# A change to a kernel

A Trainium2 kernel in Tile for eight cores. Each change is traced through the code before it is run; then its result is given, and at the end why.

## The inputs

From the reference program:

~~~python
kernel_name = 'mk_decoder_preln_d1_seqx_r4_966d47'
~~~

The reference program's inputs, by name, type and shape, before any split over the cores:

~~~text
x: bfloat16 [16, 256, 256]
ctx_768: bfloat16 [16, 77, 192]
L0_attn_w_qkv: bfloat16 [256, 768]
L0_attn_b_qkv: bfloat16 [768]
L0_attn_w_proj: bfloat16 [256, 256]
L0_attn_b_proj: bfloat16 [256]
L0_attn_bias_table: bfloat16 [225, 16]
L0_xattn_Wq: bfloat16 [256, 1024]
L0_xattn_Wk: bfloat16 [192, 1024]
L0_xattn_Wv: bfloat16 [192, 1024]
L0_xattn_Wo: bfloat16 [1024, 256]
L0_xattn_bo: bfloat16 [256]
L0_ffn_router_w: bfloat16 [256, 8]
L0_ffn_router_b: bfloat16 [8]
L0_ffn_w1: bfloat16 [8, 256, 2048]
L0_ffn_b1: bfloat16 [8, 2048]
L0_ffn_w2: bfloat16 [8, 1024, 256]
L0_ffn_b2: bfloat16 [8, 256]
~~~

## The kernel

This version passes the check below. Lines that stand in the diff are not repeated here, as marked.

~~~python
import numpy as np
import ml_dtypes
from concourse import mybir
import concourse.bass as bass
BF = mybir.dt.bfloat16
F32 = mybir.dt.float32
AF = mybir.ActivationFunctionType
ALU = mybir.AluOpType
AX = mybir.AxisListType
CORES = ("core_a", "core_b", "hbm")
def input_shard_spec():
    return {"x": (CORES, None, None), "ctx_768": (CORES, None, None)}
def _consts():
    p = np.arange(128)
    blocks, at, n = [], {}, 0
    def put(name, a):
        nonlocal n
        a = a.reshape(128, -1)
        at[name] = (n, a.shape[1])
        n += a.shape[1]
        blocks.append(a)
    put("ident", np.eye(128))
    put("ones", np.ones((128, 128)))
    qm = (np.arange(8)[None, :] == p[:, None] // 16).astype(float)
# ... lines 25 to 100 stand in the diff
            nc.sync.dma_start(out=w1[:, e], in_=wrow(ins["L0_ffn_w1"][e]))
# ... lines 102 to 201 stand in the diff
                nc.tensor.matmul(p[:, n * 256:(n + 1) * 256], lhsT=ones_row, rhs=brow[:, 0], start=False, stop=True)
# ... lines 203 to 264 stand in the diff
                while j < len(grp):
                    n, h0 = grp[j]
# ... lines 267 to 368 stand in the diff
            inc = cc.remote_dma_broadcast_einops(every[:], mine[:], remote_sem=recv, repeat="R p f -> S p R f")
            cc.wait_inc(recv, inc, acquire=[every[:]])
        out = outs[0]
        ev = every[:].rearrange("p r (b n d) -> p r b n d", b=2, n=2)
        ov = out.rearrange("(r b) t d -> t r b d", b=2)
        for b in range(2):
            nc.sync.dma_start(out=ov[4:132, :, b], in_=ev[:, :, b, 0])
            nc.scalar.dma_start(out=ov[132:256, :, b], in_=ev[0:124, :, b, 1])
            nc.sync.dma_start(out=ov[0:4, :, b], in_=ev[124:128, :, b, 1])
~~~

## The check

Each version is built for the chip and then run in the instruction-level simulator with its race detector on. The run must end, and the outputs must be finite and agree with the reference within bounds. A version can fail by a data race, a semaphore race, a deadlock, NaN or inf, wrong values, a read of memory that it has not written, or a refusal by the build. The simulator fills memory that was never written with NaN and refuses most reads of bytes that still belong to an earlier tile. Tile gives a tile its slot at its first write; tiles of one tag take their slots in the order in which the code first writes them, while other ready work may be reordered; a deadlock over slots is found when the kernel is built.

## Change 1, to the kernel above

~~~diff
--- before.py
+++ after.py
@@ -25,76 +25,89 @@
     put("qmask", np.repeat(qm[:, :, None], 8, 2))
     wm = (np.arange(16)[None, :] == p[:, None] // 8).astype(float)
     put("wmask", np.repeat(wm[:, :, None], 8, 2))
-    sel = np.zeros((128, 16, 77))
+    put("tri", (p[:, None] < p[None, :]).astype(float))
+    put("rev", np.broadcast_to(8.0 - np.arange(8), (128, 4, 8)))
+    bsel = np.zeros((128, 16, 77))
     for h in range(16):
-        sel[h, h, :] = -1.0
-    put("nsel", sel)
-    return np.concatenate(blocks, 1), at
+        bsel[h, h, :] = -1.0
+    put("nsel", bsel)
+    msk = np.zeros((128, 8, 16, 8), np.float32)
+    for i in range(8):
+        for j in range(8):
+            msk[7 + i - j, j, :, i] = 1.0
+    return np.concatenate(blocks, 1), at, msk[0:15].reshape(15, -1)
 def kernel(tc, ins, outs):
+    from contextlib import ExitStack
+    from concourse import dve_ops
     nc = tc.nc
     x = ins["x"]
-    carr, cat = _consts()
-    cdram = nc.inline_tensor(carr.astype(ml_dtypes.bfloat16), name="constb")
+    bf = ml_dtypes.bfloat16
+    carr, cat, bmask = _consts()
+    cdram = nc.inline_tensor(carr.astype(bf), name="constb")
     idram = nc.inline_tensor(np.eye(128).astype(np.float32), name="identf")
+    mdram = nc.inline_tensor(bmask.astype(bf), name="bmask")
+    iodram = nc.inline_tensor(np.broadcast_to(np.arange(512), (128, 512)).astype(np.float16), name="iota")
     wrow = lambda ap: ap.rearrange("(k p) f -> p k f", p=128)
-    from contextlib import ExitStack
-    with tc.sbuf_pool(name="w", bufs=1) as wp, tc.psum_pool(name="ps", bufs=8) as pp, ExitStack() as es:
-        tpc = tc.sbuf_pool(name="tmp", bufs=1)
-        tp = tpc.__enter__()
-        def ps32(shape):
-            t = pp.tile([128, 512], F32, tag="ps", name="ps")
-            return t
-        def ps16():
-            return pp.tile([128, 1024], BF, tag="ps", name="psb")
-        xt = wp.tile([128, 4, 256], BF, name="xt")
-        for b in range(2):
-            nc.sync.dma_start(out=xt[:, 2 * b], in_=x[b, 4:132, :])
-            nc.sync.dma_start(out=xt[0:124, 2 * b + 1], in_=x[b, 132:256, :])
-            nc.sync.dma_start(out=xt[124:128, 2 * b + 1], in_=x[b, 0:4, :])
+    flat = lambda ap: ap.rearrange("p a b -> p (a b)")
+    with tc.sbuf_pool(name="w", bufs=1) as wp, tc.psum_pool(name="ps", bufs=1) as pp, ExitStack() as es:
+        ap_ = es.enter_context(tc.sbuf_pool(name="a", bufs=1))
+        def ps32(b):
+            return pp.tile([128, 512], F32, tag=f"ps{b}", name="ps", bufs=4)
+        def ps16(b):
+            return pp.tile([128, 1024], BF, tag=f"ps{b}", name="psb", bufs=4)
+        nc.scalar.preload_act_table_set("natural_log_exp_and_others")
+        xt = ap_.tile([128, 2, 2, 256], BF, name="xt")
+        xv = x.rearrange("b t d -> t b d")
+        nc.sync.dma_start(out=xt[:, :, 0], in_=xv[4:132])
+        nc.scalar.dma_start(out=xt[0:124, :, 1], in_=xv[132:256])
+        nc.sync.dma_start(out=xt[124:128, :, 1], in_=xv[0:4])
         cb = wp.tile([128, carr.shape[1]], BF, name="cb")
         nc.scalar.dma_start(out=cb[:], in_=cdram[:])
         C = lambda k: cb[:, cat[k][0]:cat[k][0] + cat[k][1]]
         ident = C("ident")
         ones_row = C("ones")[0:1, :]
-        wqkv = wp.tile([128, 2, 768], BF, name="wqkv")
+        wqkv = ap_.tile([128, 2, 768], BF, name="wqkv")
         nc.sync.dma_start(out=wqkv[:], in_=wrow(ins["L0_attn_w_qkv"]))
-        rows = tp.tile([128, 128], BF, name="rows")
-        nc.vector.memset(rows[:], 0.0)
+        rows = ap_.tile([128, 128], BF, name="rows")
+        nc.vector.memset(rows[:].bitcast(F32), 0.0)
         nc.scalar.dma_start(out=rows[0:6, :], in_=ins["L0_attn_b_qkv"].rearrange("(c f) -> c f", f=128))
-        brow = wp.tile([1, 4, 256], BF, name="brow")
+        brow = ap_.tile([1, 4, 256], BF, name="brow")
         nc.scalar.dma_start(out=brow[:, 0], in_=ins["L0_attn_b_qkv"][512:768].unsqueeze(0))
         nc.scalar.dma_start(out=brow[:, 1], in_=ins["L0_attn_b_proj"][:].unsqueeze(0))
         nc.scalar.dma_start(out=brow[:, 2], in_=ins["L0_xattn_bo"][:].unsqueeze(0))
-        rb = wp.tile([1, 8], BF, name="rb")
-        nc.scalar.dma_start(out=rb[:], in_=ins["L0_ffn_router_b"][:].unsqueeze(0))
-        tab = ins["L0_attn_bias_table"]
-        biasr = wp.tile([128, 8], BF, name="biasr")
-        src = tab[105:120, :]
-        for i in range(8):
-            pass
-        b16 = tp.tile([15, 16], BF, name="b16")
-        nc.scalar.dma_start(out=b16[:], in_=src)
-        ctxn = tp.tile([77, 2, 192], BF, name="ctxn")
-        nc.scalar.dma_start(out=ctxn[:], in_=ins["ctx_768"].rearrange("b t d -> t b d"))
-        wproj = wp.tile([128, 2, 256], BF, name="wproj")
-        nc.scalar.dma_start(out=wproj[:], in_=wrow(ins["L0_attn_w_proj"]))
-        wk = tp.tile([128, 2, 1024], BF, name="wk")
-        wv = tp.tile([128, 2, 1024], BF, name="wv")
+        b16 = ap_.tile([15, 16], BF, name="b16")
+        nc.sync.dma_start(out=b16[:], in_=ins["L0_attn_bias_table"][105:120, :])
+        mt = ap_.tile([15, 8, 16, 8], BF, name="mt")
+        nc.sync.dma_start(out=mt[:].rearrange("p a b c -> p (a b c)"), in_=mdram[:])
+        ctxn = ap_.tile([77, 2, 192], BF, name="ctxn")
+        nc.sync.dma_start(out=ctxn[:], in_=ins["ctx_768"].rearrange("b t d -> t b d"))
+        wk = ap_.tile([128, 2, 1024], BF, name="wk")
+        wv = ap_.tile([128, 2, 1024], BF, name="wv")
         for t, k in ((wk, "L0_xattn_Wk"), (wv, "L0_xattn_Wv")):
             nc.sync.dma_start(out=t[:, 0], in_=ins[k][0:128, :])
             nc.sync.dma_start(out=t[0:64, 1], in_=ins[k][128:192, :])
-        wq = wp.tile([128, 2, 1024], BF, name="wq")
+        wproj = ap_.tile([128, 2, 256], BF, name="wproj")
+        nc.sync.dma_start(out=wproj[:], in_=wrow(ins["L0_attn_w_proj"]))
+        wq = ap_.tile([128, 2, 1024], BF, name="wq")
         nc.sync.dma_start(out=wq[:], in_=wrow(ins["L0_xattn_Wq"]))
-        wo = wp.tile([128, 8, 256], BF, name="wo")
+        wo = ap_.tile([128, 8, 256], BF, name="wo")
         nc.sync.dma_start(out=wo[:], in_=wrow(ins["L0_xattn_Wo"]))
+        rb = wp.tile([1, 8], BF, name="rb")
+        nc.sync.dma_start(out=rb[:], in_=ins["L0_ffn_router_b"][:].unsqueeze(0))
         rw = wp.tile([128, 2, 8], BF, name="rw")
-        nc.scalar.dma_start(out=rw[:], in_=wrow(ins["L0_ffn_router_w"]))
+        nc.sync.dma_start(out=rw[:], in_=wrow(ins["L0_ffn_router_w"]))
         identf = wp.tile([128, 128], F32, name="identf")
-        nc.scalar.dma_start(out=identf[:], in_=idram[:])
-        b1n = tp.tile([128, 128], BF, name="b1n")
-        nc.scalar.dma_start(out=b1n[:], in_=ins["L0_ffn_b1"][:].rearrange("e (c f) -> (e c) f", f=128))
-        b2r = wp.tile([8, 256], BF, name="b2r")
-        nc.scalar.dma_start(out=b2r[:], in_=ins["L0_ffn_b2"][:])
+        nc.sync.dma_start(out=identf[:], in_=idram[:])
+        b1n = ap_.tile([128, 128], BF, name="b1n")
+        nc.sync.dma_start(out=b1n[:], in_=ins["L0_ffn_b1"][:].rearrange("e (c f) -> (e c) f", f=128))
+        b1r = wp.tile([128, 1024], BF, name="b1r")
+        nc.gpsimd.memset(b1r[:].bitcast(F32), 0.0)
+        nc.sync.dma_start(out=b1r[0:8], in_=ins["L0_ffn_b1"][:, 0:1024])
+        b2n = ap_.tile([16, 128], BF, name="b2n")
+        nc.sync.dma_start(out=b2n[:], in_=ins["L0_ffn_b2"][:].rearrange("e (c f) -> (e c) f", f=128))
+        es8 = wp.tile([128, 8, 512], BF, name="es8")
+        iota = wp.tile([128, 512], mybir.dt.float16, name="iota")
+        nc.sync.dma_start(out=iota[:], in_=iodram[:])
         w1 = wp.tile([128, 8, 2, 2048], BF, name="w1")
         w2 = wp.tile([128, 8, 8, 256], BF, name="w2")
         for e in range(8):
@@ -102,100 +115,120 @@
             nc.sync.dma_start(out=w2[:, e], in_=wrow(ins["L0_ffn_w2"][e]))
         epsc = wp.tile([128, 1], F32, name="epsc")
         nc.vector.memset(epsc[:], 1e-5)
-        pb = ps16()
-        nc.tensor.transpose(pb[:, 0:128], rows[:], ident)
-        nc.tensor.transpose(pb[:, 128:256], b1n[:], ident)
-        bqk = wp.tile([128, 6], F32, name="bqk")
-        nc.vector.tensor_copy(bqk[:], pb[:, 0:6])
+        vpad = [ap_.tile([128, 2, 2, 1152], BF, name=f"vpad{b}") for b in range(2)]
+        mpad = [ap_.tile([128, 2, 128], BF, name=f"mpad{b}") for b in range(2)]
+        kflat = ap_.tile([128, 16 * 2 * 77], BF, name="kpad")
+        kpad = kflat[:].rearrange("p (h b t) -> p h b t", h=16, b=2)
+        v1 = ap_.tile([77, 2, 16, 65], BF, name="v1")
+        z = lambda t, pat: nc.gpsimd.memset(t[:].rearrange(pat).bitcast(F32), 0.0)
+        z(vpad[0], "p a b c -> p (a b c)")
+        z(vpad[1], "p a b c -> p (a b c)")
+        nc.gpsimd.memset(kflat[:].bitcast(F32), 0.0)
+        nc.gpsimd.memset(v1[:].rearrange("p a b c -> p (a b) c")[:, :, 64:65], 1.0)
+        z(mpad[0], "p a b -> p (a b)")
+        z(mpad[1], "p a b -> p (a b)")
+        nc.gpsimd.tensor_copy(es8[:], ident[:, 0:8].unsqueeze(2).to_broadcast([128, 8, 512]))
+        x1 = wp.tile([128, 4, 256], F32, name="x1")
+        h3b = wp.tile([128, 4, 256], BF, name="h3b")
+        MG = wp.tile([128, 4, 2, 8], BF, name="MG")
+        bqk = ap_.tile([128, 6], F32, name="bqk")
         b1t = wp.tile([128, 8, 16], F32, name="b1t")
-        nc.vector.tensor_copy(b1t[:].rearrange("p a b -> p (a b)"), pb[:, 128:256])
-        rsel = np.zeros((15, 8, 8, 128), np.float32)
-        bm = wp.tile([128, 8], F32, name="bm")
-        msk = np.zeros((15, 8, 16, 8), np.float32)
-        for i in range(8):
+        b2t = wp.tile([128, 16], F32, name="b2t")
+        bm = ap_.tile([128, 8], F32, name="bm")
+        rwf = wp.tile([128, 2, 8], F32, name="rwf")
+        def setup_q():
+            pb = ps16(0)
+            nc.tensor.transpose(pb[:, 0:128], rows[:], ident)
+            nc.vector.tensor_scalar(bqk[:, 0:2], pb[:, 0:2], 0.25, None, ALU.mult)
+            nc.vector.tensor_copy(bqk[:, 2:4], pb[:, 2:4])
+        def setup_bias():
+            mb = ap_.tile([15, 8, 16, 8], BF, name="mb")
+            nc.vector.tensor_tensor(mb[:], mt[:], b16[:].unsqueeze(1).unsqueeze(3).to_broadcast([15, 8, 16, 8]), ALU.mult)
+            pbm = ps32(1)
             for j in range(8):
-                msk[7 + i - j, j, :, i] = 1.0
-        mdram = nc.inline_tensor(msk.reshape(15, -1).astype(ml_dtypes.bfloat16), name="bmask")
-        mt = tp.tile([15, 8, 16, 8], BF, name="mt")
-        nc.scalar.dma_start(out=mt[:].rearrange("p a b c -> p (a b c)"), in_=mdram[:])
-        mb = tp.tile([15, 8, 16, 8], BF, name="mb")
-        for j in range(8):
-            nc.vector.tensor_tensor(mb[:, j], mt[:, j], b16[:].unsqueeze(2).to_broadcast([15, 16, 8]), ALU.mult)
-        pbm = ps32(None)
-        for j in range(8):
-            nc.tensor.matmul(pbm[:, j:j + 1], lhsT=mb[:, j].rearrange("p a b -> p (a b)"), rhs=C("ones")[0:15, 0:1], start=True, stop=True)
-        nc.vector.tensor_copy(bm[:], pbm[:, 0:8])
-        ctxT = tp.tile([128, 2, 2, 77], BF, name="ctxT")
-        pc = ps16()
-        for b in range(2):
-            nc.tensor.transpose(pc[:, b * 128:b * 128 + 77], ctxn[:, b, 0:128], ident[0:77, 0:77])
-            nc.tensor.transpose(pc[0:64, 256 + b * 128:256 + b * 128 + 77], ctxn[:, b, 128:192], ident[0:77, 0:77])
-        for b in range(2):
-            nc.vector.tensor_copy(ctxT[:, 0, b], pc[:, b * 128:b * 128 + 77])
-            nc.vector.tensor_copy(ctxT[0:64, 1, b], pc[0:64, 256 + b * 128:256 + b * 128 + 77])
-        kpad = wp.tile([128, 16, 2, 77], BF, name="kpad")
-        nc.gpsimd.memset(kpad[:], 0.0)
-        v1 = wp.tile([77, 2, 16, 65], BF, name="v1")
-        nc.gpsimd.memset(v1[:], 1.0)
-        for c in range(8):
-            pk = ps32(None)
-            for k in range(2):
-                kk = 128 if k == 0 else 64
-                nc.tensor.matmul(pk[:, 0:154], lhsT=wk[0:kk, k, c * 128:(c + 1) * 128], rhs=ctxT[0:kk, k].rearrange("p b t -> p (b t)"), start=(k == 0), stop=(k == 1))
-            for s in range(2):
-                sl = slice(64 * s, 64 * s + 64)
-                nc.scalar.copy(kpad[sl, 2 * c + s].rearrange("p b t -> p (b t)"), pk[sl, 0:154])
-        for b in range(2):
-            for hf in range(2):
-                pv = ps32(None)
-                for k in range(2):
-                    kk = 128 if k == 0 else 64
-                    nc.tensor.matmul(pv[0:77, :], lhsT=ctxT[0:kk, k, b], rhs=wv[0:kk, k, hf * 512:(hf + 1) * 512], start=(k == 0), stop=(k == 1))
-                nc.scalar.copy(v1[:, b, hf * 8:hf * 8 + 8, 0:64], pv[0:77, :].rearrange("p (h d) -> p h d", d=64))
-        tpc.__exit__(None, None, None)
-        sp = es.enter_context(tc.sbuf_pool(name="s", bufs=1, reuse_waits="tile"))
-        def layernorm(src, dst, n, tagp):
-            st = sp.tile([128, n, 6], F32, name=f"st{tagp}", bufs=2)
-            mv = sp.tile([128, n, 2], F32, name=f"mv{tagp}", bufs=2)
-            rs = sp.tile([128, n], F32, name=f"rs{tagp}", bufs=2)
-            for i in range(n):
+                nc.tensor.matmul(pbm[:, j:j + 1], lhsT=mb[:, j].rearrange("p a b -> p (a b)"), rhs=C("ones")[0:15, 0:1], start=True, stop=True)
+            nc.vector.tensor_copy(bm[:], pbm[:, 0:8])
+        ctxT = ap_.tile([128, 2, 2, 77], BF, name="ctxT")
+        def setup_kv():
+            pc = ps16(0)
+            for b in range(2):
+                nc.tensor.transpose(pc[:, b * 128:b * 128 + 77], ctxn[:, b, 0:128], ident[0:77, 0:77])
+                nc.tensor.transpose(pc[0:64, 256 + b * 128:256 + b * 128 + 77], ctxn[:, b, 128:192], ident[0:77, 0:77])
+            nc.scalar.copy(ctxT[:, 0], pc[:, 0:256].rearrange("p (b t) -> p b t", b=2)[:, :, 0:77])
+            nc.scalar.copy(ctxT[0:64, 1], pc[0:64, 256:512].rearrange("p (b t) -> p b t", b=2)[:, :, 0:77])
+            yield
+            for c3 in range(0, 8, 3):
+                cs = range(c3, min(8, c3 + 3))
+                pk = ps32(1)
+                for i, c in enumerate(cs):
+                    for k in range(2):
+                        kk = 128 if k == 0 else 64
+                        nc.tensor.matmul(pk[:, i * 154:(i + 1) * 154], lhsT=wk[0:kk, k, c * 128:(c + 1) * 128], rhs=flat(ctxT[0:kk, k]), start=(k == 0), stop=(k == 1))
+                n = len(cs)
+                for s in range(2):
+                    sl = slice(64 * s, 64 * s + 64)
+                    nc.scalar.copy(kpad[sl].rearrange("p (c s) b t -> p c s (b t)", s=2)[:, c3:c3 + n, s], pk[sl, 0:154 * n].rearrange("p (c f) -> p c f", f=154))
+                yield
+            for b in range(2):
+                for hf in range(2):
+                    pv = ps32(0)
+                    for k in range(2):
+                        kk = 128 if k == 0 else 64
+                        nc.tensor.matmul(pv[0:77, :], lhsT=ctxT[0:kk, k, b], rhs=wv[0:kk, k, hf * 512:(hf + 1) * 512], start=(k == 0), stop=(k == 1))
+                    nc.scalar.copy(v1[:, b, hf * 8:hf * 8 + 8, 0:64], pv[0:77, :].rearrange("p (h d) -> p h d", d=64))
+                    yield
+            pb = ps16(0)
+            nc.tensor.transpose(pb[:, 128:256], b1n[:], ident)
+            nc.tensor.transpose(pb[:, 256:272], b2n[:], ident[0:16, 0:16])
+            nc.scalar.copy(flat(b1t[:]), pb[:, 128:256])
+            nc.scalar.copy(b2t[:], pb[:, 256:272])
+            nc.scalar.copy(rwf[:], rw[:])
+            yield
+        sp = ap_
+        def layernorm(b, src, dst):
+            st = sp.tile([128, 2, 6], F32, name=f"st{b}", bufs=2)
+            mv = sp.tile([128, 2, 2], F32, name=f"mv{b}", bufs=2)
+            rs = sp.tile([128, 2], F32, name=f"rs{b}", bufs=2)
+            for i in range(2):
                 nc.vector.bn_stats(st[:, i], src[i])
                 nc.vector.bn_aggr(mv[:, i], st[:, i])
             nc.scalar.activation(rs[:], mv[:, :, 1], AF.Ln, bias=epsc[:], scale=1.0)
             nc.scalar.activation(rs[:], rs[:], AF.Exp, scale=-0.5)
-            for i in range(n):
+            for i in range(2):
                 nc.vector.tensor_scalar(dst[i], src[i], mv[:, i, 0:1], rs[:, i:i + 1], ALU.subtract, ALU.mult)
-        def to_T(h, name):
-            p = ps16()
+        def to_T(b, h):
+            p = ps16(b)
             for k in range(2):
                 for n in range(2):
                     nc.tensor.transpose(p[:, k * 256 + n * 128:k * 256 + n * 128 + 128], h[:, n, k * 128:(k + 1) * 128], ident)
-            hT = sp.tile([128, 2, 256], BF, name=name, bufs=2)
-            nc.vector.tensor_copy(hT[:].rearrange("p a b -> p (a b)"), p[:, 0:512])
+            hT = sp.tile([128, 2, 256], BF, name=f"hT{b}", bufs=1)
+            nc.scalar.copy(flat(hT[:]), p[:, 0:512])
             return hT
-        x1 = wp.tile([128, 4, 256], F32, name="x1")
-        x2 = x1
-        vpad = [wp.tile([128, 2, 2, 1152], BF, name=f"vpad{b}") for b in range(2)]
-        mpad = [wp.tile([128, 2, 128], BF, name=f"mpad{b}") for b in range(2)]
-        for b in range(2):
-            nc.gpsimd.memset(vpad[b][:], 0.0)
-            nc.gpsimd.memset(mpad[b][:], 0.0)
-        def attn(b):
-            h = sp.tile([128, 2, 256], BF, name="h1", bufs=2)
-            layernorm([xt[:, 2 * b + n] for n in range(2)], [h[:, n] for n in range(2)], 2, "a")
-            hT = to_T(h, "hT1")
+        def stream(b):
+            h = sp.tile([128, 2, 256], BF, name=f"h{b}", bufs=1)
+            layernorm(b, [xt[:, b, n] for n in range(2)], [h[:, n] for n in range(2)])
+            yield
+            hT = to_T(b, h)
+            if b == 0:
+                setup_q()
+            yield
             qk = []
             for t in range(2):
-                p = ps32(None)
+                p = ps32(b)
                 for c in range(2):
                     for k in range(2):
                         nc.tensor.matmul(p[:, c * 256:(c + 1) * 256], lhsT=wqkv[:, k, t * 256 + c * 128:t * 256 + c * 128 + 128], rhs=hT[:, k], start=(k == 0), stop=(k == 1))
-                o = sp.tile([128, 2, 256], BF, name=f"qk{t}", bufs=2)
+                o = sp.tile([128, 2, 256], BF, name=f"qk{t}{b}", bufs=1)
                 for c in range(2):
-                    nc.vector.tensor_scalar(o[:, c], p[:, c * 256:(c + 1) * 256], bqk[:, 2 * t + c:2 * t + c + 1], 0.25 if t == 0 else 1.0, ALU.add, ALU.mult)
+                    nc.scalar.activation(o[:, c], p[:, c * 256:(c + 1) * 256], AF.Identity, bias=bqk[:, 2 * t + c:2 * t + c + 1], scale=0.25 if t == 0 else 1.0)
                 qk.append(o)
             qT, kT = qk
-            p = ps32(None)
+            yield
+            qe = sp.tile([128, 64, 8, 8], BF, name=f"qe{b}", tag=f"big{b}", bufs=1)
+            for c in range(2):
+                nc.vector.tensor_tensor(qe[:, c * 32:c * 32 + 32], qT[:, c].rearrange("p (w i) -> p w i", i=8).unsqueeze(2).to_broadcast([128, 32, 8, 8]),
+                                        C("qmask").rearrange("p (h i) -> p h i", i=8).unsqueeze(1).to_broadcast([128, 32, 8, 8]), ALU.mult)
+            p = ps32(b)
             for n in range(2):
                 for k in range(2):
                     nc.tensor.matmul(p[:, n * 256:(n + 1) * 256], lhsT=hT[:, k, n * 128:(n + 1) * 128], rhs=wqkv[:, k, 512:768], start=(k == 0), stop=False)
@@ -203,62 +236,70 @@
             vdst = vpad[b][:].rearrange("p n c (a r) -> p (n c) a r", r=144)[:, :, :, 0:16]
             for n in range(2):
                 nc.scalar.copy(vdst[:, 2 * n:2 * n + 2], p[:, n * 256:(n + 1) * 256].rearrange("p (c a r) -> p c a r", c=2, r=16))
-            qe = sp.tile([128, 64, 8, 8], BF, name="qe", tag="big", bufs=3)
-            nc.vector.tensor_tensor(qe[:], qT[:].rearrange("p c (w i) -> p (c w) i", i=8).unsqueeze(2).to_broadcast([128, 64, 8, 8]),
-                                    C("qmask").rearrange("p (h i) -> p h i", i=8).unsqueeze(1).to_broadcast([128, 64, 8, 8]), ALU.mult)
-            s = ps32(None)
+            yield
+            if b == 0:
+                setup_bias()
+            s = ps32(b)
             for c in range(2):
                 for w in range(32):
                     nc.tensor.matmul(s[64 * c:64 * c + 64, w * 8:w * 8 + 8], lhsT=qe[:, c * 32 + w].rearrange("p h i -> p (h i)"), rhs=kT[:, c, w * 8:w * 8 + 8], start=True, stop=True)
             sv = s[:, 0:256].rearrange("p (w j) -> p w j", j=8)
-            sb = sp.tile([128, 32, 8], F32, name="sb", bufs=2)
-            m = sp.tile([128, 32], F32, name="m", bufs=2)
+            sb = sp.tile([128, 32, 8], F32, name=f"sb{b}", bufs=1)
+            m = sp.tile([128, 32], F32, name=f"m{b}", bufs=1)
             nc.vector.tensor_tensor(sb[:], sv, bm[:].unsqueeze(1).to_broadcast([128, 32, 8]), ALU.add)
             nc.vector.reduce_max(m[:], sb[:], axis=AX.X)
             nc.vector.tensor_tensor(sb[:], sb[:], m[:].unsqueeze(2).to_broadcast([128, 32, 8]), ALU.subtract)
             nc.scalar.activation(sb[:], sb[:], AF.Exp)
+            yield
             nc.vector.reduce_sum(m[:], sb[:], axis=AX.X)
             nc.vector.reciprocal(m[:], m[:])
-            pr = sp.tile([128, 32, 8], BF, name="pr", bufs=2)
+            pr = sp.tile([128, 32, 8], BF, name=f"pr{b}", bufs=1)
             nc.vector.tensor_tensor(pr[:], sb[:], m[:].unsqueeze(2).to_broadcast([128, 32, 8]), ALU.mult)
-            pt = ps16()
-            for n in range(2):
-                nc.tensor.transpose(pt[:, n * 128:(n + 1) * 128], pr[:].rearrange("p w j -> p (w j)")[:, n * 128:(n + 1) * 128], ident)
-            pts = sp.tile([128, 32, 8], BF, name="pts", bufs=2)
-            nc.scalar.copy(pts[:].rearrange("p a b -> p (a b)"), pt[:, 0:256])
-            pe = sp.tile([128, 32, 16, 8], BF, name="pe", tag="big", bufs=3)
-            nc.vector.tensor_tensor(pe[:], pts[:].unsqueeze(2).to_broadcast([128, 32, 16, 8]),
-                                    C("wmask").rearrange("p (h i) -> p h i", i=8).unsqueeze(1).to_broadcast([128, 32, 16, 8]), ALU.mult)
-            o = ps32(None)
-            for c in range(2):
-                for n in range(2):
+            pt = ps16(b)
+            for n in range(2):
+                nc.tensor.transpose(pt[:, n * 128:(n + 1) * 128], flat(pr[:])[:, n * 128:(n + 1) * 128], ident)
+            pts = sp.tile([128, 32, 8], BF, name=f"pts{b}", bufs=1)
+            nc.scalar.copy(flat(pts[:]), pt[:, 0:256])
+            yield
+            pe = sp.tile([128, 32, 16, 8], BF, name=f"pe{b}", tag=f"big{b}", bufs=1)
+            for n in range(2):
+                nc.vector.tensor_tensor(pe[:, n * 16:n * 16 + 16], pts[:, n * 16:n * 16 + 16].unsqueeze(2).to_broadcast([128, 16, 16, 8]),
+                                        C("wmask").rearrange("p (h i) -> p h i", i=8).unsqueeze(1).to_broadcast([128, 16, 16, 8]), ALU.mult)
+            yield
+            o = ps32(b)
+            for n in range(2):
+                for c in range(2):
                     for hh in range(8):
                         nc.tensor.matmul(o[:, c * 256 + n * 128:c * 256 + n * 128 + 128], lhsT=vpad[b][:, n, c, hh * 128:(hh + 1) * 128],
-                                         rhs=pe[:, n * 16 + c * 8 + hh].rearrange("p w i -> p (w i)"), start=(hh == 0), stop=(hh == 7))
-            oT = sp.tile([128, 2, 256], BF, name="oT", bufs=2)
-            nc.scalar.copy(oT[:].rearrange("p a b -> p (a b)"), o[:])
-            p = ps32(None)
+                                         rhs=flat(pe[:, n * 16 + c * 8 + hh]), start=(hh == 0), stop=(hh == 7))
+            oT = sp.tile([128, 2, 256], BF, name=f"oT{b}", bufs=1)
+            nc.scalar.copy(flat(oT[:]), o[:])
+            yield
+            p = ps32(b)
             for n in range(2):
                 for k in range(2):
                     nc.tensor.matmul(p[:, n * 256:(n + 1) * 256], lhsT=oT[:, k, n * 128:(n + 1) * 128], rhs=wproj[:, k], start=(k == 0), stop=False)
                 nc.tensor.matmul(p[:, n * 256:(n + 1) * 256], lhsT=ones_row, rhs=brow[:, 1], start=False, stop=True)
-            nc.vector.tensor_tensor(x1[:, 2 * b:2 * b + 2].rearrange("p a b -> p (a b)"), xt[:, 2 * b:2 * b + 2].rearrange("p a b -> p (a b)"), p[:], ALU.add)
-        def xattn(b):
-            h = sp.tile([128, 2, 256], BF, name="h2", bufs=2)
-            layernorm([x1[:, 2 * b + n] for n in range(2)], [h[:, n] for n in range(2)], 2, "x")
-            hT = to_T(h, "hT2")
-            qT = sp.tile([128, 8, 256], BF, name="xqT", tag="mid", bufs=3)
+            xb = x1[:, 2 * b:2 * b + 2]
+            nc.vector.tensor_tensor(flat(xb), flat(xt[:, b]), p[:], ALU.add)
+            h = sp.tile([128, 2, 256], BF, name=f"h{b}", bufs=1)
+            layernorm(b, [x1[:, 2 * b + n] for n in range(2)], [h[:, n] for n in range(2)])
+            yield
+            hT = to_T(b, h)
+            yield
+            qT = sp.tile([128, 8, 256], BF, name=f"xqT{b}", tag=f"mid{b}", bufs=2)
             for c2 in range(4):
-                p = ps32(None)
+                p = ps32(b)
                 for c in range(2):
                     for k in range(2):
                         cc = 2 * c2 + c
                         nc.tensor.matmul(p[:, c * 256:(c + 1) * 256], lhsT=wq[:, k, cc * 128:(cc + 1) * 128], rhs=hT[:, k], start=(k == 0), stop=(k == 1))
-                nc.scalar.mul(qT[:, 2 * c2:2 * c2 + 2].rearrange("p a b -> p (a b)"), p[:], 0.125)
+                nc.scalar.mul(flat(qT[:, 2 * c2:2 * c2 + 2]), p[:], 0.125)
+                yield
             items = [(n, hh) for n in range(2) for hh in range(16)]
             for i0 in range(0, 32, 6):
                 grp = items[i0:i0 + 6]
-                p = ps32(None)
+                p = ps32(b)
                 for j, (n, hh) in enumerate(grp):
                     nc.tensor.matmul(p[:, j * 77:(j + 1) * 77], lhsT=qT[:, hh // 2, n * 128:(n + 1) * 128], rhs=kpad[:, hh, b], start=True, stop=True)
                 j = 0
@@ -267,102 +308,188 @@
                     ln = min(len(grp) - j, 16 - h0)
                     nc.vector.reduce_max(mpad[b][:, n, h0:h0 + ln], p[:, j * 77:(j + ln) * 77].rearrange("p (a t) -> p a t", t=77), axis=AX.X)
                     j += ln
-            pm = ps16()
+                yield
+            pm = ps16(b)
             for n in range(2):
                 nc.tensor.transpose(pm[:, n * 128:(n + 1) * 128], mpad[b][:, n], ident)
-            mT = sp.tile([128, 256], BF, name="mT", bufs=1)
+            mT = sp.tile([128, 256], BF, name=f"mT{b}", bufs=1)
             nc.vector.tensor_copy(mT[:], pm[:, 0:256])
-            pT = sp.tile([77, 16, 256], BF, name="pT", tag="big", bufs=3)
+            yield
+            pT = sp.tile([77, 16, 256], BF, name=f"pT{b}", tag=f"big{b}", bufs=1)
             for h2 in range(8):
-                p = ps32(None)
+                p = ps32(b)
                 for s in range(2):
                     hh = 2 * h2 + s
                     nc.tensor.matmul(p[0:77, s * 256:(s + 1) * 256], lhsT=kpad[:, hh, b], rhs=qT[:, h2], start=True, stop=False)
                     nc.tensor.matmul(p[0:77, s * 256:(s + 1) * 256], lhsT=C("nsel")[:, hh * 77:(hh + 1) * 77], rhs=mT[:], start=False, stop=True)
-                nc.scalar.activation(pT[:, 2 * h2:2 * h2 + 2].rearrange("p a b -> p (a b)"), p[0:77, :], AF.Exp)
-            ob = sp.tile([128, 2, 16, 64], BF, name="ob", tag="mid", bufs=3)
-            r = sp.tile([128, 2, 16], F32, name="r", bufs=2)
+                nc.scalar.activation(flat(pT[:, 2 * h2:2 * h2 + 2]), p[0:77, :], AF.Exp)
+                yield
+            ob = sp.tile([128, 2, 16, 64], BF, name=f"ob{b}", tag=f"mid{b}", bufs=2)
+            r = sp.tile([128, 2, 16], F32, name=f"r{b}", bufs=1)
             for n in range(2):
                 for h0, ln in ((0, 7), (7, 7), (14, 2)):
-                    p = ps32(None)
+                    p = ps32(b)
                     for j in range(ln):
                         nc.tensor.matmul(p[:, j * 65:(j + 1) * 65], lhsT=pT[:, h0 + j, n * 128:(n + 1) * 128], rhs=v1[:, b, h0 + j], start=True, stop=True)
                     pv = p[:, 0:ln * 65].rearrange("p (a d) -> p a d", d=65)
                     nc.vector.reciprocal(r[:, n, h0:h0 + ln], pv[:, :, 64])
                     nc.vector.tensor_tensor(ob[:, n, h0:h0 + ln], pv[:, :, 0:64], r[:, n, h0:h0 + ln].unsqueeze(2).to_broadcast([128, ln, 64]), ALU.mult)
-            oT = sp.tile([128, 2, 8, 128], BF, name="xoT", tag="mid", bufs=3)
-            px = ps32(None)
-            for n in range(2):
-                p = ps16()
+                    yield
+            oT = sp.tile([128, 2, 8, 128], BF, name=f"xoT{b}", tag=f"mid{b}", bufs=2)
+            for n in range(2):
+                p = ps16(b)
                 for c in range(8):
-                    nc.tensor.transpose(p[:, c * 128:(c + 1) * 128], ob[:, n, 2 * c:2 * c + 2].rearrange("p a d -> p (a d)"), ident)
-                nc.scalar.copy(oT[:, n].rearrange("p a b -> p (a b)"), p[:])
+                    nc.tensor.transpose(p[:, c * 128:(c + 1) * 128], flat(ob[:, n, 2 * c:2 * c + 2]), ident)
+                nc.scalar.copy(flat(oT[:, n]), p[:])
+            yield
+            px = ps32(b)
+            for n in range(2):
                 for k in range(8):
                     nc.tensor.matmul(px[:, n * 256:(n + 1) * 256], lhsT=oT[:, n, k], rhs=wo[:, k], start=(k == 0), stop=False)
                 nc.tensor.matmul(px[:, n * 256:(n + 1) * 256], lhsT=ones_row, rhs=brow[:, 2], start=False, stop=True)
-            nc.vector.tensor_tensor(x2[:, 2 * b:2 * b + 2].rearrange("p a b -> p (a b)"), x1[:, 2 * b:2 * b + 2].rearrange("p a b -> p (a b)"), px[:], ALU.add)
-        for b in range(2):
-            attn(b)
-        for b in range(2):
-            xattn(b)
+            nc.vector.tensor_tensor(flat(xb), flat(xb), px[:], ALU.add)
+            yield
+            h3 = sp.tile([128, 2, 256], F32, name=f"h3{b}", bufs=1)
+            layernorm(b, [x1[:, 2 * b + n] for n in range(2)], [h3[:, n] for n in range(2)])
+            nc.gpsimd.tensor_copy(h3b[:, 2 * b:2 * b + 2], h3[:])
+            yield
+            hTf = sp.tile([128, 2, 256], F32, name=f"hTf{b}", bufs=1)
+            p = ps32(b)
+            for k in range(2):
+                for n in range(2):
+                    nc.tensor.transpose(p[:, k * 256 + n * 128:k * 256 + n * 128 + 128], h3[:, n, k * 128:(k + 1) * 128], identf[:])
+            nc.scalar.copy(flat(hTf[:]), p[:])
+            lg = ps32(b)
+            for n in range(2):
+                for k in range(2):
+                    nc.tensor.matmul(lg[:, n * 8:n * 8 + 8], lhsT=hTf[:, k, n * 128:(n + 1) * 128], rhs=rwf[:, k], start=(k == 0), stop=False)
+                nc.tensor.matmul(lg[:, n * 8:n * 8 + 8], lhsT=ones_row, rhs=rb[:], start=False, stop=True)
+            yield
+            lgv = lg[:, 0:16].rearrange("p (n e) -> p n e", e=8)
+            bc = lambda t: t.unsqueeze(2).to_broadcast([128, 2, 8])
+            mx = sp.tile([128, 2], F32, name=f"mx{b}", bufs=1)
+            cand = sp.tile([128, 2, 8], F32, name=f"cand{b}", bufs=1)
+            rev = C("rev").rearrange("p (n e) -> p n e", e=8)[:, 0:2]
+            nc.vector.reduce_max(mx[:], lgv, axis=AX.X)
+            nc.vector.tensor_tensor(cand[:], lgv, bc(mx[:]), ALU.is_equal)
+            nc.vector.tensor_tensor(cand[:], cand[:], rev, ALU.mult)
+            nc.vector.reduce_max(mx[:], cand[:], axis=AX.X)
+            nc.vector.tensor_tensor(MG[:, 2 * b:2 * b + 2, 0], rev, bc(mx[:]), ALU.is_equal)
+            nc.vector.tensor_tensor(MG[:, 2 * b:2 * b + 2, 1], rev, bc(mx[:]), ALU.is_lt)
+            yield
+        live = [stream(0), stream(1)]
+        kv = setup_kv()
+        step = 0
+        while live:
+            for g in list(live):
+                if next(g, "end") == "end":
+                    live.remove(g)
+            step += 1
+            if step >= 4:
+                next(kv, None)
+        for _ in kv:
+            pass
         es.close()
-        sp = es.enter_context(tc.sbuf_pool(name="s2", bufs=1, reuse_waits="tile"))
-        h3 = sp.tile([128, 4, 256], F32, name="h3")
-        layernorm([x2[:, n] for n in range(4)], [h3[:, n] for n in range(4)], 4, "f")
-        hTf = sp.tile([128, 2, 512], F32, name="hTf")
-        hT3 = sp.tile([128, 2, 512], BF, name="hT3")
+        sp = es.enter_context(tc.sbuf_pool(name="m", bufs=1, reuse_waits="tile"))
+        turn = [0]
+        def mp32():
+            turn[0] ^= 1
+            return ps32(turn[0])
+        def mp16():
+            turn[0] ^= 1
+            return ps16(turn[0])
+        xgs = sp.tile([128, 2, 1024], BF, name="xgs")
+        nc.gpsimd.memset(xgs[:, :, 512:1024], 0.0)
+        ye = [sp.tile([128, 2, 512], BF, name=f"ye{i}") for i in range(2)]
+        for t in ye:
+            nc.gpsimd.memset(flat(t[:]).bitcast(F32), 0.0)
+        YT = sp.tile([128, 2, 1024], BF, name="YT")
+        cnt = mp32()
+        for n in range(4):
+            nc.tensor.matmul(cnt[0:1, 0:16], lhsT=C("ones")[:, 0:1], rhs=flat(MG[:, n]), start=(n == 0), stop=(n == 3))
+        rk = mp32()
+        for n in range(4):
+            mm = [(C("ones"), MG[:, i, 1]) for i in range(4)] + [(C("ones"), MG[:, i, 0]) for i in range(n)] + [(C("tri"), MG[:, n, 0])]
+            for i, (l, r_) in enumerate(mm):
+                nc.tensor.matmul(rk[:, n * 8:n * 8 + 8], lhsT=l, rhs=r_, start=(i == 0), stop=(i == len(mm) - 1))
+        ci = sp.tile([1, 16], mybir.dt.int32, name="ci")
+        nc.vector.tensor_scalar(ci[:, 0:8], cnt[0:1, 0:8], 1.0, None, ALU.max)
+        nc.vector.tensor_copy(ci[:, 8:16], cnt[0:1, 8:16])
+        pk_ = sp.tile([128, 4, 8], F32, name="pk")
+        pos = sp.tile([128, 4], F32, name="pos")
+        nc.vector.tensor_tensor(pk_[:], rk[:, 0:32].rearrange("p (n e) -> p n e", e=8), MG[:, :, 0], ALU.mult)
+        nc.vector.reduce_sum(pos[:], pk_[:], axis=AX.X)
+        P = sp.tile([128, 4, 512], BF, name="P")
+        for n in range(4):
+            nc.vector.tensor_scalar(P[:, n], iota[:], pos[:, n:n + 1], None, ALU.is_equal)
         for k in range(2):
-            p = ps32(None)
+            p = mp32()
             for n in range(4):
-                nc.tensor.transpose(p[:, n * 128:(n + 1) * 128], h3[:, n, k * 128:(k + 1) * 128], identf[:])
-            nc.vector.tensor_copy(hTf[:, k], p[:])
-            nc.scalar.copy(hT3[:, k], p[:])
-        rwf = wp.tile([128, 2, 8], F32, name="rwf")
-        nc.vector.tensor_copy(rwf[:], rw[:])
-        lg = ps32(None)
-        for n in range(4):
+                nc.tensor.matmul(p[:], lhsT=h3b[:, n, k * 128:(k + 1) * 128], rhs=P[:, n], start=(n == 0), stop=(n == 3))
+            if k:
+                nc.scalar.copy(xgs[:, k, 0:512], p[:])
+            else:
+                nc.vector.tensor_copy(xgs[:, k, 0:512], p[:])
+        def load_n(eng, e):
+            n = eng.value_load(ci[0:1, e:e + 1], min_val=1, max_val=512)
+            eng.move_shape([eng.shape_register(e)], [[(1, n), (1, 1), (1, 1), (1, 1)]])
+        S = lambda eng, ap, e: ap.shape_from_register(eng.shape_register(e))
+        for e in range(8):
+            for eng in (nc.tensor, nc.scalar, nc.vector):
+                load_n(eng, e)
+        PT = sp.tile([128, 4, 512], BF, name="PT")
+        hs = {}
+        def up(e):
+            st = nc.gpsimd.value_load(ci[0:1, 8 + e:9 + e], min_val=0, max_val=512)
+            xge = sp.tile([128, 2, 512], BF, name="xge", bufs=3)
+            nc.gpsimd.tensor_copy(xge[:], xgs[:, :, bass.ds(st, 512)])
+            hs[e] = sp.tile([128, 8, 512], BF, name="hs", bufs=2)
+            for f in range(8):
+                pa, pg = mp32(), mp32()
+                for t, p in ((1, pg), (0, pa)):
+                    for k in range(2):
+                        nc.tensor.matmul(S(nc.tensor, p[:], e), lhsT=w1[:, e, k, t * 1024 + f * 128:t * 1024 + f * 128 + 128], rhs=S(nc.tensor, xge[:, k], e), start=(k == 0), stop=(k == 1 and t == 1))
+                nc.tensor.matmul(S(nc.tensor, pa[:], e), lhsT=b1r[:, f * 128:(f + 1) * 128], rhs=S(nc.tensor, es8[:, e], e), start=False, stop=True)
+                sg = sp.tile([128, 512], BF, name="sg", bufs=3)
+                nc.scalar.activation(S(nc.scalar, sg[:], e), S(nc.scalar, pg[:], e), AF.Sigmoid, bias=b1t[:, e, 8 + f:9 + f], scale=1.0)
+                nc.vector.custom_op(dve_ops.TENSOR_MUL_SAT, out=S(nc.vector, hs[e][:, f], e), in0=S(nc.vector, sg[:], e), in1=S(nc.vector, pa[:], e), s0=3e38, s1=-3e38)
+            return st
+        def down(e, st):
+            y = ye[e % 2]
+            for k2 in range(2):
+                p = mp32()
+                for k in range(8):
+                    nc.tensor.matmul(S(nc.tensor, p[:], e), lhsT=w2[:, e, k, k2 * 128:(k2 + 1) * 128], rhs=S(nc.tensor, hs[e][:, k], e), start=(k == 0), stop=(k == 7))
+                nc.vector.tensor_scalar(S(nc.vector, y[:, k2], e), S(nc.vector, p[:], e), b2t[:, 2 * e + k2:2 * e + k2 + 1], None, ALU.add)
+            nc.gpsimd.tensor_copy(YT[:, :, bass.ds(st, 512)], y[:])
+        st = {}
+        for e in range(8):
+            st[e] = up(e)
+            if e == 0:
+                for h2 in range(2):
+                    p = mp16()
+                    for s in range(2):
+                        for n in range(4):
+                            sb_ = 2 * h2 + s
+                            nc.tensor.transpose(p[:, s * 512 + n * 128:s * 512 + n * 128 + 128], P[:, n, sb_ * 128:sb_ * 128 + 128], ident)
+                    nc.scalar.copy(flat(PT[:, 2 * h2:2 * h2 + 2]), p[:])
+            else:
+                down(e - 1, st[e - 1])
+        down(7, st[7])
+        yS = sp.tile([128, 4, 256], BF, name="yS")
+        p = mp16()
+        for s in range(4):
             for k in range(2):
-                nc.tensor.matmul(lg[:, n * 8:n * 8 + 8], lhsT=hTf[:, k, n * 128:(n + 1) * 128], rhs=rwf[:, k], start=(k == 0), stop=False)
-            nc.tensor.matmul(lg[:, n * 8:n * 8 + 8], lhsT=ones_row, rhs=rb[:], start=False, stop=True)
-        lgv = lg[:, 0:32].rearrange("p (n e) -> p n e", e=8)
-        mx = sp.tile([128, 4], F32, name="mx")
-        nc.vector.reduce_max(mx[:], lgv, axis=AX.X)
-        oh = sp.tile([128, 4, 8], F32, name="oh")
-        nc.vector.tensor_tensor(oh[:], lgv, mx[:].unsqueeze(2).to_broadcast([128, 4, 8]), ALU.is_equal)
-        acc = x2
-        ohb = sp.tile([128, 4, 8], BF, name="ohb")
-        nc.vector.tensor_copy(ohb[:], oh[:])
-        poh = ps16()
-        for n in range(4):
-            nc.tensor.transpose(poh[0:8, n * 128:(n + 1) * 128], ohb[:, n], ident)
-        ohT = sp.tile([8, 512], BF, name="ohT")
-        nc.vector.tensor_copy(ohT[:], poh[0:8, 0:512])
+                nc.tensor.transpose(p[:, s * 256 + k * 128:s * 256 + k * 128 + 128], YT[:, k, s * 128:s * 128 + 128], ident)
+        nc.scalar.copy(flat(yS[:, 0:2]), p[:, 0:512])
+        nc.vector.tensor_copy(flat(yS[:, 2:4]), p[:, 512:1024])
+        mine = sp.tile([128, 1024], BF, name="mine")
         for n2 in range(2):
-            pbb = ps32(None)
-            for n in range(2):
-                nc.tensor.matmul(pbb[:, n * 256:(n + 1) * 256], lhsT=ohT[:, (2 * n2 + n) * 128:(2 * n2 + n + 1) * 128], rhs=b2r[:], start=True, stop=True)
-            av = acc[:, 2 * n2:2 * n2 + 2].rearrange("p a b -> p (a b)")
-            nc.vector.tensor_tensor(av, av, pbb[:], ALU.add)
-        for e in range(8):
-            hs = sp.tile([128, 8, 512], BF, name="hs", tag="big", bufs=3)
-            for f in range(8):
-                pa, pg = ps32(None), ps32(None)
-                for t, p in ((0, pa), (1, pg)):
-                    for k in range(2):
-                        nc.tensor.matmul(p[:], lhsT=w1[:, e, k, t * 1024 + f * 128:t * 1024 + f * 128 + 128], rhs=hT3[:, k], start=(k == 0), stop=(k == 1))
-                sg = sp.tile([128, 512], BF, name="sg", bufs=2)
-                nc.scalar.activation(sg[:], pg[:], AF.Sigmoid, bias=b1t[:, e, 8 + f:9 + f], scale=1.0)
-                nc.vector.scalar_tensor_tensor(hs[:, f], pa[:], b1t[:, e, f:f + 1], sg[:], ALU.add, ALU.mult)
-            for n2 in range(2):
-                py = ps32(None)
-                for n in range(2):
-                    for k in range(8):
-                        nc.tensor.matmul(py[:, n * 256:(n + 1) * 256], lhsT=hs[:, k, (2 * n2 + n) * 128:(2 * n2 + n + 1) * 128], rhs=w2[:, e, k], start=(k == 0), stop=(k == 7))
-                for n in range(2):
-                    nn = 2 * n2 + n
-                    nc.vector.scalar_tensor_tensor(acc[:, nn], py[:, n * 256:(n + 1) * 256], oh[:, nn, e:e + 1], acc[:, nn], ALU.mult, ALU.add)
-        mine = sp.tile([128, 1024], BF, name="mine")
-        nc.vector.tensor_copy(mine[:], acc[:].rearrange("p a b -> p (a b)"))
+            p = mp32()
+            for n in range(2):
+                for s in range(4):
+                    nc.tensor.matmul(p[:, n * 256:(n + 1) * 256], lhsT=PT[:, s, (2 * n2 + n) * 128:(2 * n2 + n + 1) * 128], rhs=yS[:, s], start=(s == 0), stop=(s == 3))
+            nc.vector.tensor_tensor(mine[:, n2 * 512:n2 * 512 + 512], flat(x1[:, 2 * n2:2 * n2 + 2]), p[:], ALU.add)
         every = sp.tile([128, 8, 1024], BF, name="every")
         with tc.collective(replica_groups=[list(range(8))], shared_outs=[every[:]], sems=1) as cc:
             (recv,) = cc.sems
~~~

### Trace

1. Hunks in order.
 - Constants: `tri` (128 columns), `rev` (32) and a `[15, 1024]` mask are added.
 - Pools: `tmp` and `s` become one pool `a`, opened after `w` and closed by `es.close()`. PSUM tags become `ps0` and `ps1`, with 4 slots each.
 - Loads: `xt`, `wqkv`, `wq`, `wo`, `vpad`, `kpad` and others move to `a`. `b1r`, `es8`, `iota`, `h3b`, `MG`, `b2t` join `w`.
 - Attention: the two batches become generators interleaved with `setup_kv()`.
 - Routing: dense experts become a sorted dispatch with `P`, `xgs`, `YT`, shape registers and `bass.ds(st, 512)`.
 - Tail: `mine` is built from `PT` and `yS`, and the collective stays.

2. PSUM. Two tags of 4 one-bank slots give 8 banks, which is all of PSUM. `mp32()` alternates the tags. The widest packed tile is `pk`, 3·154 = 462 fp32 columns, and `p[:, j * 65:...]` with 7 heads is 455; both are under 512. Groups inside a tile run one after another on disjoint columns, each finished before the next starts. PSUM fits.

3. Does `kpad` get its data before the scores read it? Stream yields come after layernorm, `hT`, `qk`, `v`, softmax, `pts`, `pe`, `oT`, the second layernorm, `hT`, then four `qT` pieces. The scores therefore begin on trip 15. `step >= 4` advances `kv` on trips 4 to 12: one trip for `ctxT`, three for `pk` (channels 0-2, 3-5, 6-7), four for `v1`, one for the biases. Writes precede reads in the code, so Tile records the dependence. `rwf` and `b1t` come in the same pass, before routing.

4. Are biases scaled correctly? The old form was `(p + b) * 0.25`. The new one is 0.25·p + bias, with `bqk[:, 0:2]` premultiplied by 0.25. The Trainium skill's ScalarE page gives an ACTIVATE as func(scale·in + bias), so the two agree. `bqk[:, 4:6]` is never read.

5. Do single slots lock? `big{b}` goes `qe`, `pe`, `pT`; each is last read before the next one is written. `mid{b}` has 2 slots: `xqT` and `ob`, then `xoT` takes the slot of `xqT` after the last score matmul. `h{b}` is read by `to_T` before its second use. No cycle appears.

6. Routing values. `rev` is 8 − e. `MG[.., 0]` marks the chosen expert and `MG[.., 1]` all higher ones, since `rev < mx` means a larger index. Summing `MG[.., 1]` over tokens gives each expert's start. `tri` with k < m counts earlier tokens of the same expert. `pos` is thus a permutation of 0 to 511, exact in the fp16 `iota`.

7. Bounds of the segments. `st` is at most 512 and `xgs` and `YT` have 1024 columns, so 512 + 512 ends at the edge. `xgs[:, :, 512:1024]` is zeroed. Expert 0 writes YT columns 0-511; each later expert overwrites from its own start, so stale tails are replaced. With a count of 0, n becomes 1 and one column is overwritten by the next expert, or lies at 512 and is not read. `ye` is zeroed first. No unwritten read follows here.

8. First-layer bias. `b1r` rows 8-127 are zero and `es8[:, e]` is one in row e, so the third matmul adds row e of `b1`. It runs last with `stop=True` on the group opened at k = 0. `TENSOR_MUL_SAT` multiplies under limits of ±3e38 by its name; its body is unseen, as is `move_shape`, so neither is ruled on.

9. SBUF space, pool `w`, bytes per partition.
 - `w1` 8·2·2048·2 = 65536, `w2` 32768: 98304.
 - `cb` has 128+128+64+128+128+32+1232 = 1740 columns: 3480, sum 101784.
 - `b1r` 2048, `es8` 8192, `iota` 1024, `x1` 4096, `h3b` 2048: sum 119192.
 - `identf` 512, `b1t` 512, `MG` 128, `b2t`, `rwf`, `rw`, `rb`, `epsc` about 180: about 120520.

10. Pool `a`.
 - Inputs: `xt` 2048, `wqkv` 3072, `rows` 256, `brow` 2048, `b16` 32, `mt` 2048, `ctxn` 768, `wk` and `wv` 8192, `wproj` 1024, `wq` 4096, `wo` 4096, `b1n` and `b2n` 512: 28192.
 - `vpad` 18432, `mpad` 1024, `kflat` 4928, `v1` 4160, `mb` 2048, `ctxT` 616: sum 59400.
 - Both streams: `h` 2048, `hT` 2048, `qk` 4096, `big` 16384, `sb` 2048, `pr` and `pts` 2048, `oT` 2048, `mid` 16384, `mT` 1024, `h3` 4096, `hTf` 4096: 56320, sum 115720 before small statistics.

11. Together about 236240 bytes. The Trainium skill's SBUF page gives 224 KiB active per partition (229376 bytes), about 208 KiB usable (212992) after the descriptor scratch. The total is over by roughly 23 KB against the usable figure and by nearly 7 KB against the active one.

12. Does anything let the two pools share bytes? Each name is its own tag with its own slots, and `a` stays open until `es.close()`, after both streams. All `w` tiles above are requested inside that span. As a cross-check, the earlier version sums to about 152396 for `w` plus 56608 for `s`, or 209004, under 212992, with `tmp` closed before `s` opened. The change adds some 13 KB to `w` and keeps about 14 KB of former `tmp` tiles alive; 209 + 27 agrees with 236. Only reuse of dead tiles across tags could close this, and no printed line asks for it within `a`.

13. Later space: pool `m` holds `hs` 16384, `every` 16384, `xge` 6144, `xgs`, `ye`, `YT`, `P`, `PT` 4096 each and small tiles, about 66 KB beside `w`, near 187 KB. That fits.

14. Weighing. Data flow, ordering and routing close on the printed lines. The one open fault is the space of `w` plus `a`, which depends on no schedule and would be met at the build. The forecast is a refusal for lack of SBUF; the remaining doubt is an allocator that reuses dead tiles' bytes across tags.

Verdict before the run: the build refuses it (chance of passing: 36 in 100).

### Result

The version was refused by the build.

~~~text
ValueError: Not enough space for pool "a" with 114.28125 kb per partition, max_allocated=0 in MemoryType.SB. There was 89.90625 kb per partition left
Pool allocated at kernel.py:64
~~~

## Trying a fix

Steps 9 to 12 found this fault: pool "a" asks 114.28125 kb per partition, 89.90625 kb are left beside `w`, so 24960 bytes must go. Tiles of each stream with disjoint lifetimes can share tags: `big{b}` and the slot of `vpad{b}` can hold `mid`, `h3`, `hTf` and `sb`.

~~~diff
--- before.py
+++ after.py
@@ -116,5 +116,5 @@
         epsc = wp.tile([128, 1], F32, name="epsc")
         nc.vector.memset(epsc[:], 1e-5)
-        vpad = [ap_.tile([128, 2, 2, 1152], BF, name=f"vpad{b}") for b in range(2)]
+        vpad = [ap_.tile([128, 2, 2, 1152], BF, name=f"vpad{b}", tag=f"vp{b}", bufs=1) for b in range(2)]
         mpad = [ap_.tile([128, 2, 128], BF, name=f"mpad{b}") for b in range(2)]
         kflat = ap_.tile([128, 16 * 2 * 77], BF, name="kpad")
@@ -245,5 +245,5 @@
                     nc.tensor.matmul(s[64 * c:64 * c + 64, w * 8:w * 8 + 8], lhsT=qe[:, c * 32 + w].rearrange("p h i -> p (h i)"), rhs=kT[:, c, w * 8:w * 8 + 8], start=True, stop=True)
             sv = s[:, 0:256].rearrange("p (w j) -> p w j", j=8)
-            sb = sp.tile([128, 32, 8], F32, name=f"sb{b}", bufs=1)
+            sb = sp.tile([128, 32, 8], F32, name=f"sb{b}", tag=f"big{b}", bufs=1)
             m = sp.tile([128, 32], F32, name=f"m{b}", bufs=1)
             nc.vector.tensor_tensor(sb[:], sv, bm[:].unsqueeze(1).to_broadcast([128, 32, 8]), ALU.add)
@@ -288,5 +288,5 @@
             hT = to_T(b, h)
             yield
-            qT = sp.tile([128, 8, 256], BF, name=f"xqT{b}", tag=f"mid{b}", bufs=2)
+            qT = sp.tile([128, 8, 256], BF, name=f"xqT{b}", tag=f"big{b}", bufs=1)
             for c2 in range(4):
                 p = ps32(b)
@@ -316,5 +316,5 @@
             nc.vector.tensor_copy(mT[:], pm[:, 0:256])
             yield
-            pT = sp.tile([77, 16, 256], BF, name=f"pT{b}", tag=f"big{b}", bufs=1)
+            pT = sp.tile([77, 16, 256], BF, name=f"pT{b}", tag=f"vp{b}", bufs=1)
             for h2 in range(8):
                 p = ps32(b)
@@ -325,5 +325,5 @@
                 nc.scalar.activation(flat(pT[:, 2 * h2:2 * h2 + 2]), p[0:77, :], AF.Exp)
                 yield
-            ob = sp.tile([128, 2, 16, 64], BF, name=f"ob{b}", tag=f"mid{b}", bufs=2)
+            ob = sp.tile([128, 2, 16, 64], BF, name=f"ob{b}", tag=f"big{b}", bufs=1)
             r = sp.tile([128, 2, 16], F32, name=f"r{b}", bufs=1)
             for n in range(2):
@@ -336,5 +336,5 @@
                     nc.vector.tensor_tensor(ob[:, n, h0:h0 + ln], pv[:, :, 0:64], r[:, n, h0:h0 + ln].unsqueeze(2).to_broadcast([128, ln, 64]), ALU.mult)
                     yield
-            oT = sp.tile([128, 2, 8, 128], BF, name=f"xoT{b}", tag=f"mid{b}", bufs=2)
+            oT = sp.tile([128, 2, 8, 128], BF, name=f"xoT{b}", tag=f"vp{b}", bufs=1)
             for n in range(2):
                 p = ps16(b)
@@ -350,9 +350,9 @@
             nc.vector.tensor_tensor(flat(xb), flat(xb), px[:], ALU.add)
             yield
-            h3 = sp.tile([128, 2, 256], F32, name=f"h3{b}", bufs=1)
+            h3 = sp.tile([128, 2, 256], F32, name=f"h3{b}", tag=f"big{b}", bufs=1)
             layernorm(b, [x1[:, 2 * b + n] for n in range(2)], [h3[:, n] for n in range(2)])
             nc.gpsimd.tensor_copy(h3b[:, 2 * b:2 * b + 2], h3[:])
             yield
-            hTf = sp.tile([128, 2, 256], F32, name=f"hTf{b}", bufs=1)
+            hTf = sp.tile([128, 2, 256], F32, name=f"hTf{b}", tag=f"vp{b}", bufs=1)
             p = ps32(b)
             for k in range(2):
~~~

Dropping `mid` saves 16384 bytes, sharing `h3` and `hTf` 8192, sharing `sb` 2048: 26624 against 24960, a margin of 1664. `big` runs `qe`, `sb`, `pe`, `xqT`, `ob`, `h3`; `vp` runs `vpad`, `pT`, `xoT`, `hTf`. Each last read precedes the next write by data dependence, so no slot cycle is expected. The residual risk is a second fault in the new dispatch, with its register shapes and custom operation. Chance of passing: 80 in 100.

The patched version passed the check.

The pass, not run on a chip, confirms that the shared tags fit and lock nothing. The patch cures the fault and keeps the change. It gives up some overlap: "Each last read precedes the next write by data dependence" is false for `xqT` to `ob` and `pT` to `xoT`, where the single slot adds a wait. No tag move was tested alone. `mt` and `mb`, early and short-lived, might also share slots with later tiles, though not one slot with each other, since one operation reads `mt` and writes `mb`.

## Why change 1 failed

The message gives the rule, and the Trainium skill's SBUF page gives the usable size: a pool must fit in what the open pools leave of the usable partition. Each tag takes its slots for as long as its pool is open. Before the change, `tpc.__exit__` closed `tmp` ahead of pool `s`, so the tiles of `tmp` and those of `s` were never counted together.

On a chip. The build refuses this version, so no program exists and nothing reaches a chip.

The trace in hindsight. The forecast was right. Steps 9 to 12 decided it.

Step 9 is false: "1740 columns: 3480". The listed widths add to 1840 columns, 3680 bytes, so its list gives about 120724, not "about 120520", and step 11's "about 236240" is low as well. The message gives 24960 bytes over, against "roughly 23 KB".

Step 12 is false in "adds some 13 KB to `w`": by its own 152396 the pool shrinks by over 31000 bytes. The new tiles total about 13 KB, but others moved to `a`. Its "Each name is its own tag" is false too: `qe`, `pe` and `pT` share `big{b}`, and `xqT`, `ob` and `xoT` share `mid{b}`, as steps 5 and 10 count them.

Step 2 is false in "The widest packed tile is `pk`": several tiles fill all 512 columns. Its "on disjoint columns" is false for the score tile `s`, whose two halves use the same columns on different partitions.

Step 1 is false in saying that the `[15, 1024]` mask is added: the earlier kernel already built it as `bmask`, and the change only moves it into `_consts`.

Step 10's itemised 115720 is right for the tiles that it lists. The refusal settles step 14's doubt: dead tiles were not reused across tags. The patched version puts them under shared tags, and it passed. Step 8 left unseen bodies unruled.

To carry over. When a change merges pools, moves tiles between them or adds tags, add every tag's slots, padded, for all pools open at once, and compare the sum with the usable partition size.
